# A change to a kernel

A Trainium2 kernel in Tile for eight cores. Each change is traced through the code before it is run; then its result is given, and at the end why.

## The inputs

From the reference program:

~~~python
kernel_name = 'mk_adaln_d1_jaxref_r8_700f6c'
~~~

The reference program's inputs, by name, type and shape, before any split over the cores:

~~~text
L0_attn_hidden_states: bfloat16 [4, 1024, 128]
L0_attn_Wqkv: bfloat16 [384, 128]
L0_attn_bqkv: bfloat16 [384]
L0_attn_Wd: bfloat16 [128, 128]
L0_attn_bd: bfloat16 [128]
L0_ffn_Wq: bfloat16 [512, 128]
L0_ffn_keys: bfloat16 [4, 128, 2, 64]
L0_ffn_down_embed: bfloat16 [2048, 128]
L0_ffn_up_embed: bfloat16 [2048, 128]
L0_ffn_Wg: bfloat16 [512, 128]
L0_ffn_Wu: bfloat16 [512, 128]
L0_ffn_Wd: bfloat16 [128, 512]
L0_c: bfloat16 [4, 128]
L0_wmod: bfloat16 [128, 768]
~~~

## The kernel

This version passes the check below.

~~~python
import math
import numpy as np
import ml_dtypes
import concourse.bass as bass
import concourse.tile as tile
from concourse import mybir
from concourse.kernels.custom_comms.mesh import tile_mesh_allgather_device, tile_mesh_alltoall_device
BF = mybir.dt.bfloat16
F32 = mybir.dt.float32
U32 = mybir.dt.uint32
Alu = mybir.AluOpType
Act = mybir.ActivationFunctionType
AX = mybir.AxisListType
GRP = [list(range(8))]
NF = 15
def input_shard_spec():
    return {}
def _consts():
    cols = {}
    parts = []
    pos = 0
    def put(name, arr):
        nonlocal pos
        a = np.zeros((128, arr.shape[1]), np.float32)
        a[: arr.shape[0]] = arr
        cols[name] = (pos, arr.shape[1])
        parts.append(a)
        pos += arr.shape[1]
    put("ident", np.eye(128))
    loc = np.arange(128) % 32
    put("maskL", (np.arange(32)[None] < loc[:, None]).astype(np.float32))
    put("bones", np.repeat(np.eye(4), 32, 0))
    put("eye32", (np.arange(32)[None] == loc[:, None]).astype(np.float32))
    put("iota", np.tile(np.arange(128, dtype=np.float32)[None], (128, 1)))
    put("oneB", np.stack([(np.arange(128) // 32 == b) for b in range(4)]).astype(np.float32))
    c14 = np.zeros((128, 4))
    c14[14::32, 2:4] = 1.0
    put("c14", c14)
    t = np.arange(1024, dtype=np.float32)
    C, S = np.cos(t), np.sin(t)
    Tq = np.zeros((128, 1024))
    Tk = np.zeros((128, 1024))
    sc = 8.0 ** -0.5
    for hh in range(4):
        o = 32 * hh
        Tq[o : o + 2] = C
        Tq[o + 2 : o + 8] = 1
        Tq[o + 8 : o + 10] = C
        Tq[o + 10] = -S
        Tq[o + 11] = S
        Tq[o + 12] = -S
        Tq[o + 13] = S
        Tk[o : o + 2] = C
        Tk[o + 2 : o + 8] = 1
        Tk[o + 8] = -S
        Tk[o + 9] = S
        Tk[o + 10 : o + 12] = C
        Tk[o + 12] = -S
        Tk[o + 13] = S
        Tk[o + 14] = 1
    put("Tq", Tq * sc)
    put("Tk", Tk)
    cb = np.concatenate(parts, 1)
    qf = list(range(8)) + [0, 1, 1, 0, 1, 0]
    kf = list(range(8)) + [1, 0, 0, 1, 1, 0]
    arr = np.zeros((2, 128, 576), np.float32)
    for half in range(2):
        for g in range(2):
            for hh in range(4):
                head = half * 8 + hh * 2 + g
                for f in range(14):
                    arr[half, head * 8 + qf[f], g * 128 + hh * 32 + f] = 1
                    arr[half, head * 8 + kf[f], 256 + g * 128 + hh * 32 + f] = 1
        for c in range(64):
            arr[half, half * 64 + c, 512 + c] = 1
    bf = ml_dtypes.bfloat16
    return cb.astype(bf), cols, arr.reshape(256, 576).astype(bf)
def kernel(tc, ins, outs):
    nc = tc.nc
    out = outs[0]
    x = ins["L0_attn_hidden_states"]
    cb_np, CC, arr_np = _consts()
    NCB = cb_np.shape[1]
    cbd = nc.inline_tensor(cb_np, name="cbtab")
    arrd = nc.inline_tensor(arr_np, name="arrtab")
    pid = nc.partition_id()
    bidx = pid // 2
    half = pid % 2
    def mm(o, l, r, start=True, stop=True, **k):
        return nc.tensor.matmul(o, l, r, start=start, stop=stop, skip_group_check=True, **k)
    sp_cm = tc.sbuf_pool(name="main", bufs=1)
    sp = sp_cm.__enter__()
    cb = sp.tile([128, NCB], BF, name="cb")
    arr = sp.tile([128, 576], BF, name="arr")
    wqkv = sp.tile([128, 3, 128], BF, name="wqkv")
    bqkv = sp.tile([128, 3], BF, name="bqkv")
    wmod = sp.tile([128, 768], BF, name="wmod")
    call = sp.tile([4, 128], BF, name="call")
    cown = sp.tile([128, 1], BF, name="cown")
    xres = sp.tile([128, 4, 128], BF, name="xres")
    wd_n = sp.tile([128, 128], BF, name="wd_n")
    bd = sp.tile([1, 128], BF, name="bd")
    rla = tc.sbuf_pool(name="rolla", bufs=2)
    ra = rla.__enter__()
    rl = tc.sbuf_pool(name="roll", bufs=2)
    rp = rl.__enter__()
    x_sb = rp.tile([128, 8, 128], BF, name="x_sb", tag="SW")
    xn = rp.tile([128, 8, 128], BF, name="xn", tag="SW")
    down_n = rp.tile([128, 16, 128], BF, name="down_n", tag="Q", bufs=1)
    stg = rp.tile([128, 32, 128], BF, name="stg", tag="Y", bufs=1)
    wq_n, keys_n, wg_n, wu_n, wdf_n = (stg[:, 4 * k : 4 * k + 4, :] for k in range(5))
    up_n = sp.tile([128, 16, 128], BF, name="up_n")
    def C(name, rows=128, a=0, n=None):
        p, w = CC[name]
        return cb[0:rows, p + a : p + a + (w if n is None else n)]
    c0 = CC["Tq"][0]
    nc.sync.dma_start(out=x_sb[:], in_=x[bass.ds(bidx, 1), :, :].rearrange("o (n p) d -> p (o n) d", p=128))
    nc.scalar.dma_start(out=cb[:, 0:c0], in_=cbd[:, 0:c0])
    nc.sync.dma_start(out=arr[:], in_=arrd[bass.ds(half * 128, 128), :])
    nc.scalar.dma_start(out=wqkv[:], in_=ins["L0_attn_Wqkv"].rearrange("(s p) d -> p s d", p=128))
    nc.sync.dma_start(out=cown[:], in_=ins["L0_c"][bass.ds(bidx, 1), :].rearrange("o p -> p o"))
    nc.scalar.dma_start(out=wmod[:], in_=ins["L0_wmod"][:, :])
    nc.sync.dma_start(out=bqkv[:], in_=ins["L0_attn_bqkv"].rearrange("(s p) -> p s", p=128))
    nc.scalar.dma_start(out=cb[:, c0:NCB], in_=cbd[:, c0:NCB])
    nc.sync.dma_start(out=call[:], in_=ins["L0_c"][:, :])
    nc.sync.dma_start(out=wd_n[:], in_=ins["L0_attn_Wd"][:, :])
    nc.sync.dma_start(out=bd[:], in_=ins["L0_attn_bd"].rearrange("(o d) -> o d", o=1))
    for t in range(4):
        nc.gpsimd.dma_start(out=xres[:, t, :], in_=x[:, bass.ds(pid * 32 + 256 * t, 32), :])
    wq = ins["L0_ffn_Wq"].rearrange("(p h n) d -> p n h d", p=2, h=4)
    nc.sync.dma_start(out=wq_n[0:64], in_=wq[0])
    nc.sync.dma_start(out=wq_n[64:128], in_=wq[1])
    nc.sync.dma_start(out=keys_n, in_=ins["L0_ffn_keys"].rearrange("h k p n -> k h (p n)"))
    nc.sync.dma_start(out=down_n[:], in_=ins["L0_ffn_down_embed"].rearrange("(a p) d -> p a d", p=128))
    nc.sync.dma_start(out=up_n[:], in_=ins["L0_ffn_up_embed"].rearrange("(a p) d -> p a d", p=128))
    nc.sync.dma_start(out=wg_n, in_=ins["L0_ffn_Wg"].rearrange("(a p) d -> p a d", p=128))
    nc.sync.dma_start(out=wu_n, in_=ins["L0_ffn_Wu"].rearrange("(a p) d -> p a d", p=128))
    nc.sync.dma_start(out=wdf_n, in_=ins["L0_ffn_Wd"].rearrange("d (n k) -> d n k", k=128))
    ident = C("ident")
    iota = C("iota")
    hT = sp.tile([128, 1024], BF, name="hT")
    QF = [sp.tile([128, 1024], BF, name=f"QF{g}") for g in range(2)]
    KF = [sp.tile([128, 1024], BF, name=f"KF{g}") for g in range(2)]
    AV = [sp.tile([128, 64], BF, name=f"AV{i}") for i in range(8)]
    Ep = sp.tile([128, 4, 8, 2, 32], BF, name="Ep")
    dInit = sp.tile([128, 8, 72], BF, name="dInit")
    ones = sp.tile([128, 1], BF, name="ones")
    nc.vector.memset(ones[:], 1.0)
    ones1 = sp.tile([1, 128], BF, name="ones1")
    nc.vector.memset(ones1[:], 1.0)
    nhalf = sp.tile([128, 8], F32, name="nhalf")
    nc.gpsimd.memset(nhalf[:], -0.5)
    send = [sp.tile([64, 8, 32], BF, name=f"send{t}") for t in range(4)]
    recv = [sp.tile([64, 8, 32], BF, name=f"recv{t}") for t in range(4)]
    modv = sp.tile([128, 2], F32, name="modv")
    MOD = sp.tile([128, 512], F32, name="MOD")
    wdT = sp.tile([64, 2, 128], BF, name="wdT")
    BIAS = sp.tile([128, 128], F32, name="BIAS")
    fl3 = lambda t: t.rearrange("p a b -> p (a b)")
    def silu_small(dst, src, shape, tagn):
        th = sp.tile(shape, F32, name="th" + tagn)
        nc.scalar.activation(th[:], src, Act.Tanh, scale=0.5)
        nc.vector.tensor_scalar(th[:], th[:], 1.0, 0.5, Alu.add, Alu.mult)
        nc.vector.tensor_tensor(dst, th[:], src, Alu.mult)
    pcm = tc.psum_pool(name="ps", bufs=1)
    pp = pcm.__enter__()
    state = {"att": True, "n": 0}
    def S4(nm="S"):
        return pp.tile([128, 4, 512], F32, name=nm, tag="S")
    def TF(nm="TF", shape=(128, 8, 64), dt=F32):
        return pp.tile(list(shape), dt, name=nm, tag="TF")
    def TU(nm="TU", shape=(128, 8, 32), dt=F32):
        return pp.tile(list(shape), dt, name=nm, tag="TU")
    def RAt(nm="RA", shape=(128, 128), dt=F32):
        return pp.tile(list(shape), dt, name=nm, tag="RA")
    def Wt(nm="w", shape=(128, 512), dt=F32):
        tag = "w"
        if not state["att"]:
            state["n"] += 1
            tag = ("w", "TF", "TU", "RA")[state["n"] % 4]
        return pp.tile(list(shape), dt, name=nm, tag=tag)
    scown = sp.tile([128, 1], BF, name="scown")
    st = sp.tile([128, 8, 6], F32, name="st")
    mv = sp.tile([128, 8, 2], F32, name="mv")
    rstd = sp.tile([128, 8], F32, name="rstd")
    WA = sp.tile([128, 576], BF, name="WA")
    BA = sp.tile([128, 4], F32, name="BA")
    prod = sp.tile([128, 2, 512], BF, name="prod")
    dE = sp.tile([128, 8, 8], F32, name="dE")
    Vs = sp.tile([128, 64, 8], F32, name="Vs")
    gate = {}
    def stats(c):
        ns = range(c * 4, c * 4 + 4)
        for n in ns:
            nc.vector.bn_stats(st[:, n, :], x_sb[:, n, :])
        for n in ns:
            nc.vector.bn_aggr(mv[:, n, :], st[:, n, :])
        r = slice(c * 4, c * 4 + 4)
        nc.vector.tensor_scalar(rstd[:, r], mv[:, r, 1], 1e-5, None, Alu.add)
        gate["pool"] = nc.gpsimd.tensor_tensor(rstd[:, r], rstd[:, r], nhalf[:, r], Alu.pow)
    stats(0)
    silu_small(scown[:], cown[:], [128, 1], "a")
    mps = TU("mps", (128, 2))
    mm(mps[:, 0:1], wmod[:, 0:128], scown[:])
    mm(mps[:, 1:2], wmod[:, 128:256], scown[:], start=False)
    nc.vector.tensor_copy(modv[:, 0:1], mps[:, 0:1])
    nc.vector.tensor_scalar(modv[:, 1:2], mps[:, 1:2], 1.0, None, Alu.add)
    wps = Wt("wps")
    mm(wps[:, 0:256], wqkv[:, 0, :], arr[:, 0:256])
    mm(wps[:, 256:512], wqkv[:, 1, :], arr[:, 256:512], start=False)
    nc.scalar.copy(WA[:, 0:512], wps[:])
    wps2 = Wt("wps2")
    mm(wps2[:, 0:64], wqkv[:, 2, :], arr[:, 512:576])
    nc.scalar.copy(WA[:, 512:576], wps2[:, 0:64])
    bps = RAt("bps")
    for o in range(4):
        mm(bps[:, o : o + 1], arr[:, o * 128 : o * 128 + 128], bqkv[:, o // 2 : o // 2 + 1], start=(o == 0))
    nc.vector.tensor_tensor(BA[:], bps[:, 0:4], C("c14"), Alu.add)
    stats(1)
    def lnorm(c):
        tp = (TF, TU)[c]("tp", (128, 512), BF)
        for n in range(c * 4, c * 4 + 4):
            gate["dve"] = nc.vector.tensor_scalar(xn[:, n, :], x_sb[:, n, :], mv[:, n, 0:1], rstd[:, n : n + 1], Alu.subtract, Alu.mult)
            gate["pe"] = nc.tensor.transpose(tp[:, (n % 4) * 128 : (n % 4) * 128 + 128], xn[:, n, :], ident)
        gate["act"] = nc.scalar.activation(hT[:, c * 512 : c * 512 + 512], tp[:], Act.Identity, bias=modv[:, 0:1], scale=modv[:, 1:2])
    def feats(c):
        cs = slice(c * 512, c * 512 + 512)
        fps = S4("fp")
        for g in range(2):
            for a, (F, T) in enumerate(((QF, "Tq"), (KF, "Tk"))):
                o = a * 2 + g
                fp = fps[:, o, :]
                mm(fp, WA[:, o * 128 : o * 128 + 128], hT[:, cs])
                if a == 0:
                    nc.vector.scalar_tensor_tensor(F[g][:, cs], fp, BA[:, o : o + 1], C(T)[:, cs], Alu.add, Alu.mult)
                else:
                    fa = rp.tile([128, 512], BF, name="fa")
                    nc.scalar.activation(fa[:], fp, Act.Identity, bias=BA[:, o : o + 1])
                    nc.vector.tensor_tensor(F[g][:, cs], fa[:], C(T)[:, cs], Alu.mult)
    def diagv(c):
        vp = TF("vp", (128, 4, 64))
        for n in range(4):
            mm(vp[:, n, :], hT[:, (c * 4 + n) * 128 : (c * 4 + n) * 128 + 128], WA[:, 512:576], start=(n == 0))
        dg = Wt("dg", (128, 32))
        for g in range(2):
            cs = slice(c * 512, c * 512 + 512)
            nc.vector.tensor_tensor(prod[:, g, :], QF[g][:, cs], KF[g][:, cs], Alu.mult)
            for i in range(4):
                k = i * 128
                mm(dg[:, i * 8 + g : i * 8 + 8 : 2], prod[:, g, k : k + 128], C("bones"), start=(g == 0 and i == 0))
        r = slice(c * 4, c * 4 + 4)
        nc.scalar.activation(fl3(dE[:, r, :]), dg[:], Act.Exp)
        nc.scalar.copy(fl3(Vs[:, c * 32 : c * 32 + 32, :]), fl3(vp[:]))
        nc.vector.tensor_tensor(
            dInit[:, r, 0:64].rearrange("p i (h c) -> p i h c", c=8),
            Vs[:, c * 32 : c * 32 + 32, :].rearrange("p (i h) c -> p i h c", i=4),
            dE[:, r, :].unsqueeze(3).to_broadcast([128, 4, 8, 8]),
            Alu.mult,
        )
    def packed(c):
        ep = S4("ep")
        for i in range(4):
            for g in range(2):
                for hh in range(4):
                    r = slice(32 * hh, 32 * hh + NF)
                    for s in range(4):
                        sl = slice((c * 4 + i) * 128 + 32 * s, (c * 4 + i) * 128 + 32 * s + 32)
                        o = (i * 2 + g) * 32
                        mm(ep[32 * s : 32 * s + 32, hh, o : o + 32], QF[g][r, sl], KF[g][r, sl], start=(i == 0 and g == 0))
        for hp in range(2):
            nc.scalar.activation(
                Ep[:, hp * 2 : hp * 2 + 2, c * 4 : c * 4 + 4].rearrange("p h b c d -> p h (b c d)"), ep[:, hp * 2 : hp * 2 + 2, 0:256], Act.Exp
            )
    ETs, TPs, done = {}, {}, set()
    def scores(i):
        ETs[i] = ET = ra.tile([128, i + 1, 8, 128], BF, name=f"ET{i}", tag=f"ET{i % 4}", bufs=1)
        qs = slice(i * 128, i * 128 + 128)
        for j0 in range(0, i + 1, 4):
            nj = min(4, i + 1 - j0)
            for g in range(2):
                s4 = S4("s_")
                for jj in range(nj):
                    for hh in range(4):
                        r = slice(32 * hh, 32 * hh + NF)
                        js = slice((j0 + jj) * 128, (j0 + jj) * 128 + 128)
                        mm(s4[:, hh, jj * 128 : jj * 128 + 128], KF[g][r, js], QF[g][r, qs], start=(jj == 0))
                for hh in range(4):
                    nc.scalar.activation(
                        ET[:, j0 : j0 + nj, hh * 2 + g, :], s4[:, hh, 0 : nj * 128].rearrange("p (j q) -> p j q", q=128), Act.Exp
                    )
                yield 1
        done.add(i)
    def tphase(i):
        while i not in done:
            yield 1
        ET = ETs[i]
        PT = (TF, TU)[i % 2]
        EpL = ra.tile([128, 4, 2, 32], BF, name="EpL")
        nc.gpsimd.tensor_tensor(
            EpL[:], Ep[:, :, i, :, :], C("maskL").unsqueeze(1).to_broadcast([128, 8, 32]).rearrange("p (a b) d -> p a b d", a=4), Alu.mult
        )
        dZ = ra.tile([128, 8], F32, name="dZ")
        nc.vector.reduce_sum(dZ[:], EpL[:].rearrange("p a b d -> p (a b) d"), axis=AX.X)
        nc.gpsimd.tensor_tensor(dInit[:, i, 64:72], dZ[:], dE[:, i, :], Alu.add)
        Z = PT("Z", (128, 8))
        mm(Z[:], ident, dInit[:, i, 64:72])
        for j in range(i):
            for h in range(8):
                mm(Z[:, h : h + 1], ET[:, j, h, :], ones[:, 0:1], start=False)
        for s in range(1, 4):
            for h in range(8):
                mm(Z[32 * s : 32 * s + 32, h : h + 1], ET[0 : 32 * s, i, h, 32 * s : 32 * s + 32], ones[0 : 32 * s, 0:1], start=False)
        yield 2
        Zi = ra.tile([128, 8], F32, name="Zi", bufs=4)
        nc.vector.reciprocal(Zi[:], Z[:])
        F = ra.tile([128, 8, 32], BF, name="F0")
        FT = ra.tile([128, 8, 32], BF, name="FT0")
        nc.gpsimd.tensor_tensor(F[:], EpL[:].rearrange("p a b d -> p (a b) d"), Zi[:].unsqueeze(2).to_broadcast([128, 8, 32]), Alu.mult)
        nc.vector.transpose(fl3(FT[:]), fl3(F[:]))
        FTT = ra.tile([128, 8, 64], BF, name="FTT1")
        nc.gpsimd.tensor_tensor(FTT[:, :, 32:64], FT[:], C("eye32").unsqueeze(1).to_broadcast([128, 8, 32]), Alu.add)
        NT, cur = FT, F
        for k in range(1, 6):
            lo, hi = (0 if k < 5 else 32), (32 if k == 1 else 64)
            pa = PT("pa", (128, 8, 64))
            for h in range(8):
                for s in range(4):
                    r = slice(32 * s, 32 * s + 32)
                    rhs = NT[r, h, :] if k == 1 else FTT[r, h, lo:hi]
                    mm(pa[r, h, lo:hi], cur[r, h, :], rhs, start=(h == 0))
            if k == 5:
                TT = ra.tile([128, 8, 32], BF, name="T5", bufs=4)
                nc.vector.tensor_tensor(TT[:], pa[:, :, 32:64], FTT[:, :, 32:64], Alu.add)
                break
            new = ra.tile([128, 8, 64], BF, name=f"FTT{k + 1}") if k > 1 else FTT
            nxt = ra.tile([128, 8, 32], BF, name=f"F{k}")
            nc.scalar.copy(new[:, :, 0:32], pa[:, :, 0:32])
            nc.vector.transpose(nxt[:], new[:, :, 0:32])
            if k > 1:
                nc.vector.tensor_tensor(new[:, :, 32:64], pa[:, :, 32:64], FTT[:, :, 32:64], Alu.add)
            FTT, cur = new, nxt
            yield 2
        TPs[i] = TT, Zi
        yield 1
    def chain(i):
        ET, (TT, Zi) = ETs[i], TPs[i]
        RA = RAt("RA", (128, 256))
        mm(RA[:, 0:64], ident, dInit[:, i, 0:64])
        for j in range(i):
            for h in range(8):
                mm(RA[:, h * 8 : h * 8 + 8], ET[:, j, h, :], AV[j][:, h * 8 : h * 8 + 8], start=False)
        for s in range(4):
            r = slice(32 * s, 32 * s + 32)
            if s:
                for h in range(8):
                    mm(RA[r, h * 8 : h * 8 + 8], ET[0 : 32 * s, i, h, 32 * s : 32 * s + 32], AV[i][0 : 32 * s, h * 8 : h * 8 + 8], start=False)
            R = ra.tile([128, 64], BF, name="R")
            nc.vector.tensor_tensor(
                R[r, :].rearrange("p (h c) -> p h c", c=8),
                RA[r, 0:64].rearrange("p (h c) -> p h c", c=8),
                Zi[r, :].unsqueeze(2).to_broadcast([32, 8, 8]),
                Alu.mult,
            )
            yield 1
            for h in range(8):
                mm(RA[r, 64 + h * 8 : 72 + h * 8], TT[r, h, :], R[r, h * 8 : h * 8 + 8], start=(h == 0))
            nc.vector.tensor_copy(AV[i][r, :], RA[r, 64:128])
            yield 1
        mm(RA[0:64, 128:256], AV[i][:], ident)
        nc.vector.tensor_copy(fl3(send[i // 2][:, (i % 2) * 4 : (i % 2) * 4 + 4, :]), RA[0:64, 128:256])
        if i % 2 == 1:
            tile_mesh_alltoall_device(tc, recv[i // 2][:], send[i // 2][:], replica_groups=GRP)
    def run(g):
        for _ in g:
            pass
    lnorm(0)
    feats(0)
    lnorm(1)
    packed(0)
    run(scores(0))
    diagv(0)
    run(tphase(0))
    keysT = sp.tile([128, 4, 128], BF, name="keysT")
    downT = sp.tile([128, 16, 128], BF, name="downT")
    wgT = sp.tile([128, 4, 128], BF, name="wgT")
    wuT = sp.tile([128, 4, 128], BF, name="wuT")
    wdfT = sp.tile([128, 4, 128], BF, name="wdfT")
    wdfull = sp.tile([128, 128], BF, name="wdfull")
    Wc = sp.tile([128, 1024], BF, name="Wc")
    bvb = sp.tile([128, 128], BF, name="bvb")
    xb = sp.tile([128, 4, 128], F32, name="xb")
    gaT, sbT, cbT, gbT = (MOD[:, k * 128 : k * 128 + 128] for k in range(4))
    def prep():
        sc4 = sp.tile([4, 128], F32, name="sc4")
        silu_small(sc4[:], call[:], [4, 128], "b")
        sc3 = sp.tile([4, 3, 128], BF, name="sc3")
        scr = sp.tile([4, 128], F32, name="scr")
        nc.vector.tensor_copy(sc3[:, 0, :], sc4[:])
        nc.vector.tensor_tensor(scr[:], sc4[:], sc3[:, 0, :], Alu.subtract)
        nc.vector.tensor_copy(sc3[:, 1, :], scr[:])
        nc.vector.tensor_tensor(scr[:], scr[:], sc3[:, 1, :], Alu.subtract)
        nc.vector.tensor_copy(sc3[:, 2, :], scr[:])
        tq = Wt("tq", (128, 3, 4), BF)
        for n in range(3):
            nc.tensor.transpose(tq[:, n, :], sc3[:, n, :], ident[0:4, 0:4])
        scT = sp.tile([128, 3, 4], BF, name="scT")
        nc.vector.tensor_copy(scT[:], tq[:])
        yield 1
        mods = sp.tile([4, 768], F32, name="mods")
        for c, (lo, hi) in enumerate(((0, 512), (512, 768))):
            m4 = Wt("m4")
            for n in range(3):
                mm(m4[0:4, 0 : hi - lo], scT[:, n, :], wmod[:, lo:hi], start=(n == 0), stop=(n == 2))
            nc.scalar.copy(mods[:, lo:hi], m4[0:4, 0 : hi - lo])
            yield 1
        mexp = sp.tile([4, 512], F32, name="mexp")
        mabs = sp.tile([4, 128], F32, name="mabs")
        sgn = sp.tile([4, 128], F32, name="sgn")
        for src, dst in ((256, 0), (640, 384)):
            nc.scalar.activation(mabs[:], mods[:, src : src + 128], Act.Abs)
            nc.gpsimd.tensor_scalar(sgn[:], mods[:, src : src + 128], 0.0, 2.0, Alu.is_ge, Alu.mult)
            nc.gpsimd.tensor_scalar(sgn[:], sgn[:], -1.0, None, Alu.add)
            nc.gpsimd.tensor_scalar(mabs[:], mabs[:], 0.25, None, Alu.max)
            nc.gpsimd.tensor_tensor(mexp[:, dst : dst + 128], sgn[:], mabs[:], Alu.mult)
        nc.gpsimd.tensor_copy(mexp[:, 128:256], mods[:, 384:512])
        nc.gpsimd.tensor_scalar(mexp[:, 256:384], mods[:, 512:640], 1.0, None, Alu.add)
        yield 3
        oneB = sp.tile([4, 128], F32, name="oneB")
        nc.gpsimd.tensor_copy(oneB[:], C("oneB", 4))
        me = Wt("me")
        mm(me[:], oneB[:], mexp[:])
        nc.scalar.copy(MOD[:], me[:])
        yield 1
        def tgrp(dst, srcs):
            t1 = Wt("t1", (128, 1024), BF)
            for n, sr in enumerate(srcs):
                nc.tensor.transpose(t1[:, n * 128 : n * 128 + 128], sr, ident)
            nc.scalar.copy(dst, t1[:, 0 : len(srcs) * 128])
        for a in range(4):
            tgrp(fl3(downT[:, a * 4 : a * 4 + 4, :]), [down_n[:, a * 4 + n, :] for n in range(4)])
            yield 1
        tgrp(fl3(keysT[:]), [keys_n[:, n, :] for n in range(4)])
        yield 1
        tgrp(fl3(wgT[:]), [wg_n[:, n, :] for n in range(4)])
        yield 1
        tgrp(fl3(wuT[:]), [wu_n[:, n, :] for n in range(4)])
        yield 1
        tgrp(fl3(wdfT[:]), [wdf_n[:, n, :] for n in range(4)])
        yield 1
        t1 = Wt("t1", (128, 1024), BF)
        nc.tensor.transpose(t1[:, 0:128], wd_n[:], ident)
        nc.tensor.transpose(t1[0:64, 128:256], wd_n[:, 0:64], ident)
        nc.tensor.transpose(t1[0:64, 256:384], wd_n[:, 64:128], ident)
        nc.scalar.copy(wdfull[:], t1[:, 0:128])
        nc.scalar.copy(fl3(wdT[:]), t1[0:64, 128:384])
        yield 1
        for p in range(2):
            wcp = Wt("wcp")
            for h in range(4):
                r = slice(64 * p, 64 * p + 64)
                mm(wcp[:, h * 128 : h * 128 + 128], wq_n[r, h, :], keysT[r, h, :], start=(h == 0))
            nc.scalar.copy(Wc[:, p * 512 : p * 512 + 512], wcp[:])
            yield 1
        nc.gpsimd.tensor_copy(bvb[:], bqkv[:, 2:3].to_broadcast([128, 128]))
        bp = Wt("bp")
        mm(bp[:, 0:128], bvb[:], wdfull[:], stop=False)
        mm(bp[:, 0:128], ones1[:], bd[:], start=False)
        nc.vector.tensor_tensor(BIAS[:], bp[:, 0:128], gaT, Alu.mult)
        nc.gpsimd.tensor_tensor(xb[:], xres[:], BIAS[:].unsqueeze(1).to_broadcast([128, 4, 128]), Alu.add)
        yield 1
    with tc.issue_after(gate["pool"].ins):
        iotaY = sp.tile([128, 128, 32], BF, name="iotaY")
        nc.gpsimd.tensor_copy(iotaY[:], iota.unsqueeze(2).to_broadcast([128, 128, 32]))
    def ffn(t):
        W = Wt
        tanh = t < 2
        xo = rp.tile([128, 128], F32, name="xo")
        rc = rp.tile([64, 2, 128], BF, name="rc")
        nc.gpsimd.tensor_copy(rc[:].rearrange("p h (b u) -> p h b u", u=32), recv[t][:].rearrange("p (b h) u -> p h b u", h=2))
        ap_ = W("ap_")
        for hf in range(2):
            mm(ap_[:, 0:128], rc[:, hf, :], wdT[:, hf, :], start=(hf == 0), stop=(hf == 1))
        nc.vector.tensor_tensor(xo[:], ap_[:, 0:128], gaT, Alu.mult)
        nc.vector.tensor_tensor(xo[:], xo[:], xb[:, t, :], Alu.add)
        st2 = rp.tile([128, 6], F32, name="st2")
        mv2 = rp.tile([128, 2], F32, name="mv2")
        rs2 = rp.tile([128, 1], F32, name="rs2")
        nc.vector.bn_stats(st2[:], xo[:])
        nc.vector.bn_aggr(mv2[:], st2[:])
        nc.vector.tensor_scalar(rs2[:], mv2[:, 1:2], 1e-5, None, Alu.add)
        nc.gpsimd.tensor_tensor(rs2[:], rs2[:], nhalf[:, 0:1], Alu.pow)
        hn = rp.tile([128, 128], F32, name="hn")
        nc.vector.tensor_scalar(hn[:], xo[:], mv2[:, 0:1], rs2[:], Alu.subtract, Alu.mult)
        nc.vector.tensor_tensor(hn[:], hn[:], cbT, Alu.mult)
        hb = rp.tile([128, 128], BF, name="hb")
        nc.vector.tensor_tensor(hb[:], hn[:], sbT, Alu.add)
        yield 4
        tps = W("tps", (128, 128), BF)
        nc.tensor.transpose(tps[:], hb[:], ident)
        h2 = rp.tile([128, 128], BF, name="h2")
        nc.vector.tensor_copy(h2[:], tps[:])
        yield 1
        vx = rp.tile([128, 8, 8], F32, name="vx")
        vi = rp.tile([128, 8, 8], U32, name="vi")
        for p in range(2):
            sim = W("sim")
            mm(sim[:], h2[:], Wc[:, p * 512 : p * 512 + 512])
            for q in range(4):
                nc.vector.max(vx[:, p * 4 + q, :], sim[:, q * 128 : q * 128 + 128])
            for q in range(4):
                nc.vector.max_index(vi[:, p * 4 + q, :], vx[:, p * 4 + q, :], sim[:, q * 128 : q * 128 + 128])
            yield 2
        vf = rp.tile([128, 8, 8], F32, name="vf")
        nc.gpsimd.tensor_copy(vf[:], vi[:])
        cand = rp.tile([128, 4, 8, 8], F32, name="cand")
        nc.vector.tensor_tensor(
            cand[:], vx[:, 0:4, :].unsqueeze(3).to_broadcast([128, 4, 8, 8]), vx[:, 4:8, :].unsqueeze(2).to_broadcast([128, 4, 8, 8]), Alu.add
        )
        top = rp.tile([128, 4, 8], F32, name="top")
        pk = rp.tile([128, 4, 8], U32, name="pk")
        for h in range(4):
            nc.vector.max(top[:, h, :], cand[:, h].rearrange("p a b -> p (a b)"))
        for h in range(4):
            nc.vector.max_index(pk[:, h, :], top[:, h, :], cand[:, h].rearrange("p a b -> p (a b)"))
        ij = rp.tile([128, 2, 32], U32, name="ij")
        pkf = pk[:].rearrange("p a b -> p (a b)")
        nc.vector.tensor_scalar(ij[:, 0], pkf, 3, None, Alu.logical_shift_right)
        nc.vector.tensor_scalar(ij[:, 1], pkf, 7, None, Alu.bitwise_and)
        ijf = rp.tile([128, 2, 32], F32, name="ijf")
        nc.gpsimd.tensor_copy(ijf[:], ij[:])
        oh = rp.tile([128, 64, 8], F32, name="oh")
        nc.vector.tensor_tensor(
            oh[:], fl3(ijf[:]).unsqueeze(2).to_broadcast([128, 64, 8]), iota[:, 0:8].unsqueeze(1).to_broadcast([128, 64, 8]), Alu.is_equal
        )
        nc.gpsimd.tensor_tensor(
            oh[:].rearrange("p (a k) i -> p a k i", a=8),
            oh[:].rearrange("p (a k) i -> p a k i", a=8),
            vf[:].unsqueeze(2).to_broadcast([128, 8, 8, 8]),
            Alu.mult,
        )
        pe = rp.tile([128, 4, 8], F32, name="pe")
        nc.vector.tensor_tensor(pe[:], top[:], top[:, :, 0:1].to_broadcast([128, 4, 8]), Alu.subtract)
        nc.scalar.activation(pe[:], pe[:], Act.Exp)
        ps = rp.tile([128, 4], F32, name="psm")
        nc.vector.reduce_sum(ps[:], pe[:], axis=AX.X)
        nc.vector.reciprocal(ps[:], ps[:])
        if tanh:
            nc.vector.tensor_scalar(ps[:], ps[:], 0.5, None, Alu.mult)
        VV = rp.tile([128, 3, 4, 8], BF, name="VV")
        nc.vector.tensor_tensor(VV[:, 2], pe[:], ps[:].unsqueeze(2).to_broadcast([128, 4, 8]), Alu.mult)
        ixy = rp.tile([128, 2, 32], F32, name="ixy")
        nc.vector.reduce_sum(fl3(ixy[:]), oh[:], axis=AX.X)
        big = rp.tile([128, 32], F32, name="big")
        nc.vector.tensor_scalar(big[:], ixy[:, 0], 16.0, 127.0, Alu.is_ge, Alu.mult)
        vfl = VV[:].rearrange("p a b c -> p a (b c)")
        nc.vector.tensor_tensor(vfl[:, 1], big[:], ixy[:, 1], Alu.max)
        nc.vector.tensor_scalar(vfl[:, 0], ixy[:, 0], 15.0, None, Alu.min)
        SW = rp.tile([128, 128, 16], BF, name="SW")
        for a in range(4):
            w_ = W("w_")
            for n in range(4):
                mm(w_[:, n * 128 : n * 128 + 128], downT[:, a * 4 + n, :], h2[:], start=(n == 0))
            swv = SW[:, :, a * 4 : a * 4 + 4].rearrange("p t x -> p x t")
            wv = w_[:].rearrange("p (b t) -> p b t", t=128)
            if tanh:
                th = rp.tile([128, 4, 128], BF, name="th")
                nc.scalar.activation(fl3(th[:]), w_[:], Act.Tanh, scale=0.5)
                nc.vector.scalar_tensor_tensor(swv, th[:], 1.0, wv, Alu.add, Alu.mult)
            else:
                nc.scalar.activation(swv, wv, Act.Silu)
            yield 1
        mg = W("mg")
        for n in range(4):
            mm(mg[:, n * 128 : n * 128 + 128], wgT[:, n, :], h2[:], start=(n == 0))
        sgt = rp.tile([128, 512], F32, name="sgt", bufs=1)
        if tanh:
            nc.scalar.activation(sgt[:], mg[:], Act.Tanh, scale=0.5)
            nc.vector.scalar_tensor_tensor(sgt[:], sgt[:], 1.0, mg[:], Alu.add, Alu.mult)
        else:
            nc.scalar.activation(sgt[:], mg[:], Act.Silu)
        yield 1
        mu = W("mu")
        for n in range(4):
            mm(mu[:, n * 128 : n * 128 + 128], wuT[:, n, :], h2[:], start=(n == 0))
        am = rp.tile([128, 4, 128], BF, name="am")
        nc.vector.scalar_tensor_tensor(fl3(am[:]), sgt[:], 0.5 if tanh else 1.0, mu[:], Alu.mult, Alu.mult)
        yield 1
        vt = W("vt")
        for t4 in range(4):
            for v in range(3):
                mm(vt[32 * t4 : 32 * t4 + 32, v * 32 : v * 32 + 32], vfl[:, v], ident[:, 32 * t4 : 32 * t4 + 32], start=(v == 0))
        vts = rp.tile([128, 3, 32], BF, name="vts")
        nc.vector.tensor_copy(fl3(vts[:]), vt[:, 0:96])
        X = rp.tile([128, 16, 32], BF, name="X")
        nc.vector.tensor_tensor(X[:], iotaY[:, 0:16, :], vts[:, 0].unsqueeze(1).to_broadcast([128, 16, 32]), Alu.is_equal)
        nc.vector.tensor_tensor(X[:], X[:], vts[:, 2].unsqueeze(1).to_broadcast([128, 16, 32]), Alu.mult)
        Y = rp.tile([128, 128, 32], BF, name="Y", bufs=1)
        for c in range(4):
            cs = slice(c * 32, c * 32 + 32)
            nc.vector.tensor_tensor(Y[:, cs, :], iotaY[:, cs, :], vts[:, 1].unsqueeze(1).to_broadcast([128, 32, 32]), Alu.is_equal)
        yield 4
        Q = rp.tile([128, 16, 128], BF, name="Q", bufs=1)
        for t4 in range(4):
            r = slice(32 * t4, 32 * t4 + 32)
            if state["att"]:
                G = W("G", (128, 32, 16))
            else:
                if t4 == 0:
                    g4 = S4("G4")
                G = g4[:, t4, :].rearrange("p (q x) -> p q x", x=16)
            for q in range(32):
                mm(G[:, q, :], Y[r, :, q], X[r, :, q], start=(q == 0))
            nc.vector.tensor_tensor(Q[:, :, r].rearrange("p x t -> p t x"), G[:, :, :], SW[:, r, :], Alu.mult)
            yield 1
        o_ = W("o_")
        for n in range(4):
            mm(o_[:, 0:128], am[:, n, :], wdfT[:, n, :], start=(n == 0), stop=False)
        for n in range(16):
            mm(o_[:, 0:128], Q[:, n, :], up_n[:, n, :], start=False, stop=(n == 15))
        fo = rp.tile([128, 128], F32, name="fo")
        nc.vector.tensor_tensor(fo[:], o_[:, 0:128], gbT, Alu.mult)
        ob = rp.tile([128, 128], BF, name="ob")
        nc.vector.tensor_tensor(ob[:], fo[:], xo[:], Alu.add)
        every = rp.tile([128, 8, 128], BF, name="every")
        tile_mesh_allgather_device(tc, every[:], ob[:], "R p f -> S p R f", replica_groups=GRP)
        for b in range(4):
            nc.sync.dma_start(out=out[b, 256 * t : 256 * t + 256, :].rearrange("(r u) d -> u r d", u=32), in_=every[32 * b : 32 * b + 32, :, :])
        yield 1
    class Lane:
        def __init__(self, gens):
            self.q, self.w = list(gens), 0
        def step(self):
            if self.w > 1:
                self.w -= 1
                return
            while self.q:
                try:
                    self.w = next(self.q[0])
                    return
                except StopIteration:
                    self.q.pop(0)
        def finish(self):
            while self.q:
                self.w = 0
                self.step()
    run(prep())
    feats(1)
    run(scores(1))
    run(tphase(1))
    packed(1)
    diagv(1)
    run(scores(2))
    with tc.manual_schedule(engines={mybir.EngineType.PE}):
        back = []
        tl = [Lane([]), Lane([])]
        tl[0].q.append(tphase(2))
        sl = Lane([])
        for i in range(8):
            if i + 3 < 8:
                sl.q.append(scores(i + 3))
                tl[(i + 3) % 2].q.append(tphase(i + 3))
            for _ in chain(i):
                tl[0].step()
                tl[1].step()
                sl.step()
                for l in back:
                    l.step()
            while i + 1 < 8 and i + 1 not in TPs:
                tl[0].step()
                tl[1].step()
                sl.step()
            if i in (1, 3, 5):
                lane = Lane([ffn(i // 2)])
                lane.w = 4
                back.append(lane)
    state["att"] = False
    for l in back:
        l.finish()
    run(ffn(3))
    for cm in (pcm, rl, rla, sp_cm):
        cm.__exit__(None, None, None)
~~~

## The check

Each version is built for the chip and then run in the instruction-level simulator with its race detector on. The run must end, and the outputs must be finite and agree with the reference within bounds. A version can fail by a data race, a semaphore race, a deadlock, NaN or inf, wrong values, a read of memory that it has not written, or a refusal by the build. The simulator fills memory that was never written with NaN and refuses most reads of bytes that still belong to an earlier tile. Tile gives a tile its slot at its first write; tiles of one tag take their slots in the order in which the code first writes them, while other ready work may be reordered; a deadlock over slots is found when the kernel is built.

## Change 1, to the kernel above

~~~diff
--- before.py
+++ after.py
@@ -229,6 +229,8 @@
         for g in range(2):
             for a, (F, T) in enumerate(((QF, "Tq"), (KF, "Tk"))):
                 o = a * 2 + g
+                if o != 0:
+                    yield 1
                 fp = fps[:, o, :]
                 mm(fp, WA[:, o * 128 : o * 128 + 128], hT[:, cs])
                 if a == 0:
@@ -238,9 +240,10 @@
                     nc.scalar.activation(fa[:], fp, Act.Identity, bias=BA[:, o : o + 1])
                     nc.vector.tensor_tensor(F[g][:, cs], fa[:], C(T)[:, cs], Alu.mult)
     def diagv(c):
-        vp = TF("vp", (128, 4, 64))
+        vp = RAt("vp", (128, 4, 64))
         for n in range(4):
             mm(vp[:, n, :], hT[:, (c * 4 + n) * 128 : (c * 4 + n) * 128 + 128], WA[:, 512:576], start=(n == 0))
+        yield 1
         dg = Wt("dg", (128, 32))
         for g in range(2):
             cs = slice(c * 512, c * 512 + 512)
@@ -257,6 +260,7 @@
             dE[:, r, :].unsqueeze(3).to_broadcast([128, 4, 8, 8]),
             Alu.mult,
         )
+        yield 1
     def packed(c):
         ep = S4("ep")
         for i in range(4):
@@ -271,6 +275,7 @@
             nc.scalar.activation(
                 Ep[:, hp * 2 : hp * 2 + 2, c * 4 : c * 4 + 4].rearrange("p h b c d -> p h (b c d)"), ep[:, hp * 2 : hp * 2 + 2, 0:256], Act.Exp
             )
+        yield 1
     ETs, TPs, done = {}, {}, set()
     def scores(i):
         ETs[i] = ET = ra.tile([128, i + 1, 8, 128], BF, name=f"ET{i}", tag=f"ET{i % 4}", bufs=1)
@@ -288,7 +293,7 @@
                     nc.scalar.activation(
                         ET[:, j0 : j0 + nj, hh * 2 + g, :], s4[:, hh, 0 : nj * 128].rearrange("p (j q) -> p j q", q=128), Act.Exp
                     )
-                yield 1
+                yield 1 if nj < 3 else 3
         done.add(i)
     def tphase(i):
         while i not in done:
@@ -344,7 +349,7 @@
         yield 1
     def chain(i):
         ET, (TT, Zi) = ETs[i], TPs[i]
-        RA = RAt("RA", (128, 256))
+        RA = RAt("RA", (128, 128))
         mm(RA[:, 0:64], ident, dInit[:, i, 0:64])
         for j in range(i):
             for h in range(8):
@@ -366,20 +371,14 @@
                 mm(RA[r, 64 + h * 8 : 72 + h * 8], TT[r, h, :], R[r, h * 8 : h * 8 + 8], start=(h == 0))
             nc.vector.tensor_copy(AV[i][r, :], RA[r, 64:128])
             yield 1
-        mm(RA[0:64, 128:256], AV[i][:], ident)
-        nc.vector.tensor_copy(fl3(send[i // 2][:, (i % 2) * 4 : (i % 2) * 4 + 4, :]), RA[0:64, 128:256])
+        at = Wt("at")
+        mm(at[0:64, 0:128], AV[i][:], ident)
+        nc.vector.tensor_copy(fl3(send[i // 2][:, (i % 2) * 4 : (i % 2) * 4 + 4, :]), at[0:64, 0:128])
         if i % 2 == 1:
             tile_mesh_alltoall_device(tc, recv[i // 2][:], send[i // 2][:], replica_groups=GRP)
     def run(g):
         for _ in g:
             pass
-    lnorm(0)
-    feats(0)
-    lnorm(1)
-    packed(0)
-    run(scores(0))
-    diagv(0)
-    run(tphase(0))
     keysT = sp.tile([128, 4, 128], BF, name="keysT")
     downT = sp.tile([128, 16, 128], BF, name="downT")
     wgT = sp.tile([128, 4, 128], BF, name="wgT")
@@ -591,26 +590,34 @@
                 mm(vt[32 * t4 : 32 * t4 + 32, v * 32 : v * 32 + 32], vfl[:, v], ident[:, 32 * t4 : 32 * t4 + 32], start=(v == 0))
         vts = rp.tile([128, 3, 32], BF, name="vts")
         nc.vector.tensor_copy(fl3(vts[:]), vt[:, 0:96])
-        X = rp.tile([128, 16, 32], BF, name="X")
+        X = rp.tile([128, 16, 32], BF, name="X", bufs=1)
         nc.vector.tensor_tensor(X[:], iotaY[:, 0:16, :], vts[:, 0].unsqueeze(1).to_broadcast([128, 16, 32]), Alu.is_equal)
-        nc.vector.tensor_tensor(X[:], X[:], vts[:, 2].unsqueeze(1).to_broadcast([128, 16, 32]), Alu.mult)
+        pm = rp.tile([128, 4, 32], BF, name="pm")
+        nc.vector.tensor_tensor(pm[:], vts[:, 2].unsqueeze(1).to_broadcast([128, 4, 32]), C("bones").unsqueeze(2).to_broadcast([128, 4, 32]), Alu.mult)
+        XB = rp.tile([128, 4, 16, 32], BF, name="XB", bufs=1)
+        nc.vector.tensor_tensor(XB[:], X[:].unsqueeze(1).to_broadcast([128, 4, 16, 32]), pm[:].unsqueeze(2).to_broadcast([128, 4, 16, 32]), Alu.mult)
         Y = rp.tile([128, 128, 32], BF, name="Y", bufs=1)
         for c in range(4):
             cs = slice(c * 32, c * 32 + 32)
             nc.vector.tensor_tensor(Y[:, cs, :], iotaY[:, cs, :], vts[:, 1].unsqueeze(1).to_broadcast([128, 32, 32]), Alu.is_equal)
         yield 4
         Q = rp.tile([128, 16, 128], BF, name="Q", bufs=1)
-        for t4 in range(4):
-            r = slice(32 * t4, 32 * t4 + 32)
+        for u in range(4):
             if state["att"]:
-                G = W("G", (128, 32, 16))
+                G = W("G")[:]
             else:
-                if t4 == 0:
+                if u == 0:
                     g4 = S4("G4")
-                G = g4[:, t4, :].rearrange("p (q x) -> p q x", x=16)
-            for q in range(32):
-                mm(G[:, q, :], Y[r, :, q], X[r, :, q], start=(q == 0))
-            nc.vector.tensor_tensor(Q[:, :, r].rearrange("p x t -> p t x"), G[:, :, :], SW[:, r, :], Alu.mult)
+                G = g4[:, u, :]
+            for q in range(8):
+                mm(G[:, q * 64 : q * 64 + 64], Y[:, :, u * 8 + q], XB[:, :, :, u * 8 + q].rearrange("p a b -> p (a b)"), start=(q == 0))
+            ql = slice(u * 8, u * 8 + 8)
+            nc.vector.tensor_tensor(
+                Q[:].rearrange("p x (a q) -> p q a x", a=4)[:, ql],
+                G.rearrange("p (q a x) -> p q a x", a=4, x=16),
+                SW[:].rearrange("p (a q) x -> p q a x", a=4)[:, ql],
+                Alu.mult,
+            )
             yield 1
         o_ = W("o_")
         for n in range(4):
@@ -643,33 +650,46 @@
             while self.q:
                 self.w = 0
                 self.step()
-    run(prep())
-    feats(1)
-    run(scores(1))
-    run(tphase(1))
-    packed(1)
-    diagv(1)
-    run(scores(2))
+    def early():
+        yield from feats(1)
+        yield from scores(1)
+        yield from packed(1)
+        yield from scores(2)
+        yield from diagv(1)
     with tc.manual_schedule(engines={mybir.EngineType.PE}):
+        lnorm(0)
+        run(feats(0))
+        run(packed(0))
+        run(scores(0))
+        lnorm(1)
+        run(diagv(0))
+        tl = [Lane([tphase(0), tphase(2)]), Lane([tphase(1)])]
+        sl = Lane([early(), prep()])
         back = []
-        tl = [Lane([]), Lane([])]
-        tl[0].q.append(tphase(2))
-        sl = Lane([])
+        while 0 not in TPs:
+            tl[0].step()
+            tl[1].step()
+            sl.step()
+        sl = [sl, Lane([])]
         for i in range(8):
             if i + 3 < 8:
-                sl.q.append(scores(i + 3))
+                sl[1].q.append(scores(i + 3))
                 tl[(i + 3) % 2].q.append(tphase(i + 3))
             for _ in chain(i):
                 tl[0].step()
                 tl[1].step()
-                sl.step()
+                sl[0].step()
+                sl[1].step()
                 for l in back:
                     l.step()
             while i + 1 < 8 and i + 1 not in TPs:
                 tl[0].step()
                 tl[1].step()
-                sl.step()
+                sl[0].step()
+                sl[1].step()
             if i in (1, 3, 5):
+                if i == 1:
+                    sl[0].finish()
                 lane = Lane([ffn(i // 2)])
                 lane.w = 4
                 back.append(lane)
~~~

### Trace

1. The diff, hunk by hunk.
   - `feats`: becomes a generator; `fps` (tag S, 4 banks) is now held across three yields.
   - `diagv`: `vp` moves from tag TF to tag RA, with a yield between the `vp` matmuls and the `dg` part, and another at the end.
   - `packed`: one yield at its end.
   - `scores`: yields 3 instead of 1 when `nj >= 3`.
   - `chain`: `RA` shrinks to 128 columns; the final transpose goes to a new tile `at`, tag w.
   - The straight-line start (`lnorm` to `tphase(0)`) is removed and reappears inside the manual section.
   - `ffn`: `X` gets one buffer; new `pm` and `XB`; the G loop runs over u (8 tokens of each 32-token block) instead of t4.
   - The driver: `early()`, `prep()` and the tphases are interleaved in lanes, all under `manual_schedule` on PE.

2. PSUM space. The pool has `bufs=1`. Tag S takes 4×2 KiB, four banks. TF, TU, RA and w each hold at most 2 KiB per partition, one bank each. The total is eight of eight banks. `vp` is 4×64×4 = 1024 bytes, so RA still fits one bank, as do the later `Wt` tiles of 512 fp32.

3. Startup order. `lnorm(0)` writes hT columns 0..511; `feats(0)` reads WA and hT; `packed(0)` and `scores(0)` read QF and KF columns 0..511. `lnorm(1)` takes TU and fills the other half. `diagv(0)` takes RA after `bps`, whose last reader is the `BA` add, issued earlier. Does anything write RA between `diagv(0)`'s `vp` matmuls and its `Vs` copy? `run(diagv(0))` drains the generator without interleaving, so that copy closes it.

4. The lanes before the first chain, counted. `Lane.step` skips a turn while `w > 1`. `tphase(0)` finds 0 in `done`, and its six pieces yield 2,2,2,2,2,1. They run at steps 1, 3, 5, 7, 9 and 11, and `TPs[i] = TT, Zi` happens at step 11. The loop `while 0 not in TPs` therefore makes 11 trips, and `sl` is stepped 11 times.

5. The same 11 trips for `sl`, running `early()`.
   - Steps 1, 2, 3: `feats(1)` with o = 0, 2, 1.
   - Step 4: o = 3, then `scores(1)` g=0 (nj=2, yield 1).
   - Step 5: `scores(1)` g=1.
   - Step 6: `done.add(1)`, then `packed(1)`.
   - Step 7: `scores(2)` g=0; nj=3, so `yield 1 if nj < 3 else 3` gives w=3.
   - Steps 8 and 9: w goes to 2, then 1.
   - Step 10: `scores(2)` g=1, w=3 again.
   - Step 11: w=2.
   The loop exits with `yield from diagv(1)` not yet begun.

6. Does `fps` collide with another S tile while held? Its uses end at step 4. S tiles up to there come only from this same lane, and `sl[1]` has no scores until the chain loop. Later S tiles in the manual section, `s4` and `ep`, are written and consumed with no yield in between. No second S tile lands among the `fp` matmuls.

7. Where does `diagv(1)` fall? The i=0 loop enters `for _ in chain(i)`. The first `next` writes `RA = RAt("RA", (128, 128))` through `mm(RA[:, 0:64], ident, ...)`, makes R for s=0 and yields. `sl[0].step()` is step 12: w goes from 2 to 1. The second `next` issues the eight s=0 matmuls into `RA[r, 64 + ...]`, copies to AV and yields. `sl[0].step()` is step 13: `scores(2)` finishes with `done.add(2)`, and `diagv(1)` starts. It calls `vp = RAt("vp", (128, 4, 64))` and issues four matmuls into it.

8. Can `vp` obtain a slot there? Tag RA has one slot, held by chain(0)'s `RA`. Chain(0) still has work for s = 1, 2, 3: `mm(RA[r, h * 8 ...], ET[0 : 32 * s, 0, ...], ..., start=False)`, the reads into R, the TT matmuls and the copies to AV. `RA` cannot be released until all of these complete. They come after the four `vp` matmuls in the code.

9. Could PE issue chain(0)'s remaining matmuls first? The whole section is under `tc.manual_schedule(engines={mybir.EngineType.PE})`, which takes PE out of the scheduler's reordering and fixes the printed order. The Trainium skill's TensorE page says MATMULs start and complete in program order, with only weight loads pulled ahead, so the chip offers no escape. The first `vp` matmul waits for RA's release; that release waits for PE instructions queued behind `vp`. This is a cycle. The printed lines do not show the body of `manual_schedule`, but its argument and the lane design are meaningful only with PE in written order.

10. Is the count fragile? `vp` would miss the conflict only if it ran by step 11 and its last reader, the `Vs` copy in the next piece, were also issued before chain(0)'s first matmul. With nj=3 taking the pause of 3, it runs at step 13. Chain(0) has eight yields, so its span covers `sl[0]` steps 12 to 19; a shift of one step either way still lands inside it. The next piece, which reads `vp`, comes at step 14, also inside chain(0).

11. The other tags in the interleave. `tphase(0)` and `tphase(2)` share lane 0 and TF, in sequence; `tphase(1)` and then `tphase(3)` use TU in lane 1. Tag w: `prep`'s tq, m4, me, t1, wcp and bp, and ffn's tiles, are each consumed before their yield. `at` is written and copied out after chain's last yield. These produce no second cycle.

12. The ffn rewrite. `pm[p,a,q]` is weight times `bones[p,a]`, and `XB` masks X to the block of p. Contracting all 128 partitions of `Y[:, :, u*8+q]` with 64 columns gives, for each block a, the sum formerly taken over 32 partitions. Eight q of 64 columns fill 512, one bank. Q and SW views both index token a*32+q, matching the p q a x order of G. `vts`, `bones`, `X` and `pm` are written earlier under those names, and the inputs are in SBUF. `XB` is 4096 bytes, `pm` 512 in two buffers less 1024 saved on X, a small growth. Values agree.

13. `prep()` in the lane: `sl[0].finish()` at i=1 precedes the first `ffn` lane, so MOD, Wc and downT have writers before their readers, and staging in tags Y and Q is read before reuse.

14. Weighing: the arithmetic and the other slots hold. The deciding fault is `vp` in tag RA, first written while chain(0) still owns the only RA slot, with PE in fixed order. It depends on no timing, since the interleave is fixed at trace time. The forecast is a slot deadlock found when the kernel is built.

Verdict before the run: it deadlocks (chance of passing: 5 in 100).

### Result

The version deadlocked.

~~~text
concourse.bass_interp.DeadlockException: Deadlock detected!
Tile EpL_2021 (needed by I-2022, InstTensorTensor from kernel.py::304) is waiting for a slot of tag 'EpL' (without tag= or offset=, a tile's tag is its name) of pool 'rolla' (bufs=2); all of that tag's slots are held by EpL_1089, EpL_1417.
Tile vp_1074 (needed by I-1075, InstMatmult from kernel.py::90) is waiting for a slot of tag 'RA' of pool 'ps' (bufs=1); all of that tag's slots are held by RA_1001.
If the tiles on a line above must be live at the same time, raise bufs= for their tag or give some of them another tag.
Core 0, ins I-1076, InstMatmult from kernel.py::90 deadlocked waiting for instruction I-1075, InstMatmult from kernel.py::90 to start in instruction I-1076
Core 0, ins I-1077, InstMatmult from kernel.py::90 deadlocked waiting for instruction I-1075, InstMatmult from kernel.py::90 to start in instruction I-1077
Core 0, ins I-1081, InstMatmult from kernel.py::90 deadlocked waiting for instruction I-1080, InstMatmult from concourse/kernels/
~~~

## Trying a fix

Steps 7 to 9 found this fault: vp_1074, needed by I-1075, is `diagv(1)`'s first matmul, and RA_1001 is chain(0)'s `RA` holding the one slot of tag RA. A repair must finish both pieces of `diagv(1)` before chain(0); its position after `scores(2)` is the fault.

~~~diff
--- before.py
+++ after.py
@@ -655,6 +655,6 @@
         yield from scores(1)
         yield from packed(1)
+        yield from diagv(1)
         yield from scores(2)
-        yield from diagv(1)
     with tc.manual_schedule(engines={mybir.EngineType.PE}):
         lnorm(0)
~~~

`diagv(1)` now runs at steps 7 and 8 of the 11 trips, so `vp` is written and copied before chain(0) takes RA. Its columns come from `feats(1)`, finished at step 4. The halves of `scores(2)` move to steps 9 and 12 and `prep` to 15; `tphase(2)` simply waits longer. No tile grows. A second cycle hidden by the first, or an SBUF or race fault in the new ffn code, remains possible, but the recount shows none. Chance of passing: 86 in 100.

The patched version passed the check.

The pass confirms that finishing `diagv(1)` before `chain(0)` removes the reported deadlock; the patched version was not run on a chip. The patch cures the fault. It keeps `vp` in tag RA and every yield, and gives up placing `diagv(1)` in `chain(0)`, while the second half of `scores(2)` now falls there. The position still relies on the lane counts. Giving `vp` another tag would be a second place to mend, so the try's words that a repair must finish both pieces before `chain(0)` are too strict. Two details of the try need correcting. `prep` does not move: it begins at step 15 in both versions. Of the inputs of `diagv(1)` only the `dg` part's come from `feats(1)`; the `vp` matmuls read the half of `hT` that `lnorm(1)` wrote.

## Why change 1 failed

Rule: a tile of a one-slot tag must not be first written, on an engine of fixed order, while the slot's holder has uses that are written later on that engine or that wait for work written later there. It follows from the code and the message. In the passing kernel `vp` had tag TF, and the plain call `diagv(1)` was traced before any chain, so neither the tag nor the place could set it against a chain's `RA`.

On a chip. The build stops while the instructions are being ordered, so no program exists and nothing reaches a chip.

The trace in hindsight. Steps 7 to 9 decided it and hold; the recount gives 11 trips, `vp` at step 13 and `chain(0)` at steps 12 to 19.

Step 10 is false in "would miss the conflict only if it ran by step 11": RA's last use, the s=3 copy into AV, is traced before the eighth yield, so `vp` at step 19 or later, with its copy traced before `chain(1)` begins, would also miss it (not run). Its second condition is too strict as well: the `Vs` copy runs on ScalarE and needs only the `vp` matmuls, so with `vp` written at step 11 a copy traced after `chain(0)`'s first matmul would not be held behind it (not run).

Step 9 left the body of `manual_schedule` open, and the deadlock bears its reading out. No later `chain(0)` matmul reads anything that `vp` feeds, so only the fixed PE order can keep them behind `vp`'s first matmul. The lines on I-1076 and I-1077 do not show this alone: by their numbers these are `vp`'s own next matmuls, into the same tile.

Step 11's finding of no second cycle and step 12's of equal values fit the pass of the patched version, which keeps the ffn rewrite and the other tags. The EpL line was likely a consequence: it went with the same patch.

To carry over. When work is moved into interleaved generators on an engine of fixed order, count the steps at which each tile of a one-slot tag is first written, and check that every use of the previous holder on that engine, and all work there that its other uses wait for, is written before it.
